# Macaron transformer layer: expert feed-forward, causal grouped-query attention, expert feed-forward

A Trainium2 kernel in raw Bass, and a series of changes to it. Each change is traced through the code, then its result is given.

The kernel runs a mixture-of-experts feed-forward block, causal grouped-query attention and a second feed-forward block over 4096 tokens, with hand-placed semaphores ordering its engines. Attention walks 16 units, one per batch and key head; in 12 steps the PE scores the current unit, ACT takes exponentials, the PE multiplies by the values, and 38 score pieces for the next unit's row maxima are computed in between. Pieces, maxima transposes and output transposes share PSUM banks 0 to 2 through `Ring`: the PE and the DVE each count items, `a_in` says that an item is filled and `a_out` that it has been read, so both must use one order. The negated maxima pass through `wb`, a PE transpose and `wt` into rows `WROW:K2` of `qs`, written by Pool (`a_wp`) and the DVE (`a_wr`). By the Trainium skill's page "PSUM — Partial Sum Buffer", an increment attached to an engine instruction fires on its completion, matmuls complete in program order, and the ScalarE, VectorE and GpSimd queues are strict FIFO.

## The inputs

The reference program's inputs, by name, type and shape:

~~~text
L0_attn_qkv: float32 [4, 1024, 128]
L0_attn_Wq: float32 [128, 128]
L0_attn_bq: float32 [128]
L0_attn_Wk: float32 [128, 32]
L0_attn_bk: float32 [32]
L0_attn_Wv: float32 [128, 32]
L0_attn_bv: float32 [32]
L0_attn_Wo: float32 [128, 128]
L0_attn_bo: float32 [128]
L0_attn_slopes: float32 [16]
L0_ffn_gate_w: float32 [8, 128]
L0_ffn_lb_bias: float32 [8]
L0_ffn_expert_gate_w: float32 [8, 64, 128]
L0_ffn_expert_up_w: float32 [8, 64, 128]
L0_ffn_expert_down_w: float32 [8, 128, 64]
L0_ffn_shared_gate_w: float32 [128, 128]
L0_ffn_shared_up_w: float32 [128, 128]
L0_ffn_shared_down_w: float32 [128, 128]
~~~

## The kernel

This version passes the check below. Parts that the changes do not touch are left out, as marked.

~~~python
from collections import namedtuple
from contextlib import ExitStack
import concourse.bass as bass
from concourse import mybir
F32 = mybir.dt.float32
BF16 = mybir.dt.bfloat16
ALU = mybir.AluOpType
ACT = mybir.ActivationFunctionType
AX = mybir.AxisListType
P = 128
BATCH, SEQ, DM = 4, 1024, 128
TILES = BATCH * SEQ // P
GT = 4
GN = GT * P
GROUPS = TILES // GT
HEADS, KVH, DH = 16, 4, 8
HPG = HEADS // KVH
UNITS = BATCH * KVH
EXPERTS, INTER = 8, 64
HT = (EXPERTS * INTER + 2 * INTER) // P
MT = EXPERTS * INTER // P
EPS = 1e-5
QSCALE = float(DH) ** -0.5
BIAS_ROWS = 15
PROD = 16
RUNS = [(0, 3), (1, 2), (2, 1)]
PARTS = sum(n for _, n in RUNS)
PRODS = DH * PARTS
K1 = 96
WROW = 96
K2 = WROW + 2 * HPG
LOADS = 3
STORES = 2 * len(RUNS)
HALF = 512
QT = HALF // P
STEPS = [(j, kt) for j in range(2) for kt in range(QT * (j + 1))]
NSTEP = len(STEPS)
NEXP = NSTEP * HPG
def pass1_pieces():
    out = []
    for t in range(SEQ // P):
        w = P * (t % QT + 1)
        per = {1: 4, 2: 2, 3: 1, 4: 1}[t % QT + 1]
        for h in range(0, HPG, per):
            out.append((t, h, per, HALF * (t // QT), w, True))
        if t >= QT:
            out += [(t, h, 1, 0, HALF, False) for h in range(HPG)]
    return out
PIECES = pass1_pieces()
NP1 = len(PIECES)
FIRST_HALF = sum(t < QT for t, *_ in PIECES)
PER_STEP = [3, 3, 2, 2, 4, 4, 4, 4, 4, 4, 3, 1]
assert sum(PER_STEP) == NP1 and len(PER_STEP) == NSTEP and NP1 % 2 == 0 and NEXP % 3 == 0
STEP_START = [sum(PER_STEP[:s]) for s in range(NSTEP)]
RING, SBANK, OBANK = 3, 3, 7
START_ITEMS = NP1 + 1
UNIT_ITEMS = NP1 + 4
POOL_HEADS = [range(HPG), range(HPG // 2, HPG)]
START_T = HPG + 10
W1_STEP = 0
OT1_STEP = 2
OT0_STEP = 7
W0_STEP = 7
FFN_SEMS = ("ve", "rs", "xn", "T", "xT", "xA", "gl", "lg", "sig", "sel", "mT", "mk", "G", "U", "sg", "h", "tot", "tops",
            "wds", "Y", "yT", "T2", "x", "ch_up", "ch_down", "ve2", "rs2", "xn2", "Tb", "xTb", "Q", "K", "V", "qf",
            "kf", "pq", "pk", "ch_k", "v", "dw0", "dw1", "out")
FfnSems = namedtuple("FfnSems", FFN_SEMS)
def after(eng, sem, value):
    if not isinstance(value, int) or value > 0:
        eng.wait_ge(sem, value)
class Chain:
    def __init__(self, eng, sem):
        self.eng, self.sem = eng, sem
        self.base, self.n = 0, 0
    def at(self, base):
        self.base, self.n = base, 0
    def link(self, ins):
        self.n += 1
        ins.then_inc(self.sem, 1)
        self.eng.wait_ge(self.sem, self.base + self.n)
class Ring:
    def __init__(self):
        self.base, self.bank0, self.n = 0, 0, 0
    def unit(self, i, first):
        before = START_ITEMS if first else START_ITEMS - 1 + UNIT_ITEMS * i
        self.base, self.n = before, 0
        self.bank0 = (START_ITEMS if first else START_ITEMS - 1) % RING
    def take(self):
        at = self.bank0 + self.n, self.base + self.n
        self.n += 1
        return at[0] % RING, at[1]
assert UNIT_ITEMS % RING == 0
def over_groups(eng, body):
    body(0, 0, True, False)
    body(1, 1, False, False)
    body(2, 0, False, False)
    with eng.Fori(1, (GROUPS - 2) // 2) as r:
        body(2 * r + 1, 1, False, False)
        body(2 * r + 2, 0, False, False)
    body(GROUPS - 1, 1, False, True)
def over_units(eng, body):
    body(0, 0, True, False)
    with eng.Fori(0, (UNITS - 2) // 2) as r:
        body(2 * r + 1, 1, False, False)
        body(2 * r + 2, 0, False, False)
    body(UNITS - 1, 1, False, True)
def macaron(nc, dram, out):
    ctx = ExitStack()
    with ctx:
        def sb(name, shape, dt=F32):
            return ctx.enter_context(nc.sbuf_tensor(name, shape, dt))
        def sem(name):
            return ctx.enter_context(nc.semaphore(name))
        ps = ctx.enter_context(nc.psum_tensor("ps", [P, 8, 512], F32))
        q_scr = nc.dram_tensor("q_scr", [BATCH, HEADS * DH, PARTS, SEQ], BF16, kind="Internal").ap()
        k_scr = nc.dram_tensor("k_scr", [BATCH, KVH * DH, PARTS, SEQ], BF16, kind="Internal").ap()
        bias_scr = nc.dram_tensor("bias_scr", [HEADS, BIAS_ROWS + 1, SEQ], BF16, kind="Internal").ap()
        q_units = q_scr.rearrange("b (g h d) r n -> (b g) h (d r) n", g=KVH, h=HPG)
        k_units = k_scr.rearrange("b (g d) r n -> (b g) (d r) n", g=KVH)
        c128 = sb("c128", [P, 3 * P + HPG + EXPERTS])
        ident = c128[:, 0:P]
        onehot = c128[:, 3 * P:3 * P + HPG]
        rank = c128[:, 3 * P + HPG:3 * P + HPG + EXPERTS]
        cb = sb("cb", [P, 3 * P], BF16)
        ident_b, mask_qk, mask_kq = cb[:, 0:P], cb[:, P:2 * P], cb[:, 2 * P:3 * P]
        krows = sb("krows", [BIAS_ROWS + 1, SEQ])
        qpos = sb("qpos", [HEADS, SEQ])
        esel_f = sb("esel_f", [EXPERTS, MT * P])
        esel = sb("esel", [EXPERTS, MT * P], BF16)
        ones = sb("ones", [P, P])
        mhalf = sb("mhalf", [P, GT])
# ... lines 132 to 144 left out
        bo = sb("bo", [P, P])
        slope = sb("slope", [HEADS, 8])
        sparts = sb("sparts", [HEADS, 3], BF16)
        x = sb("x", [P, TILES, P])
        h_all = sb("h_all", [P, GROUPS, HT, GN])
        stats = sb("stats", [P, 2, GT, 6])
        mv = sb("mv", [P, 2, GT, 2])
        ve = sb("ve", [P, 2, GT])
        rstd = sb("rstd", [P, 2, GT])
        idle = sb("idle", [P, 2])
        xn = sb("xn", [P, GT, P])
        xnT = sb("xnT", [P, 2, GN])
        sg = sb("sg", [P, 2, GN])
        routed = sb("routed", [P, TILES, 2, EXPERTS])
        unsel = sb("unsel", [P, TILES, EXPERTS], BF16)
        unsel_g = sb("unsel_g", [P, 2, GT, EXPERTS], BF16)
        maskT = sb("maskT", [EXPERTS, 2, GN], BF16)
        tot = sb("tot", [P, 2, EXPERTS])
        wmean = sb("wmean", [P, 3, EXPERTS])
# ... lines 164 to 168 left out
        qp = sb("qp", [P, 2, 3, GN], BF16)
        kp = sb("kp", [KVH * DH, 2, 3, GN], BF16)
        v_all = sb("v_all", [P, UNITS, SEQ // P, DH])
        qs = sb("qs", [P, 2, HPG, SEQ], BF16)
        ks = sb("ks", [P, 2, SEQ], BF16)
        vb = sb("vb", [P, 2, SEQ // P, 32])
        mx = sb("mx", [P, 2, 2, QT, HPG])
        mm_ = sb("mm_", [P, QT, HPG])
        wb = sb("wb", [P, QT, 2 * HPG], BF16)
        wt = sb("wt", [P, 2, HALF], BF16)
        osb = sb("osb", [P, 2, HALF])
        rden = sb("rden", [P, QT * HPG])
        attn = sb("attn", [P, UNITS, SEQ // P, HPG * DH])
        pr = h_all[:, 0:3, 0:HPG, :]
        SW = TILES * EXPERTS
        choice = h_all[:, GROUPS - 1, 0:MT, :].rearrange("p a n -> p (a n)")
        lg, sc, *pick = [choice[:, n * SW:n * SW + SW].rearrange("p (t e) -> p t e", e=EXPERTS) for n in range(7)]
        top = [choice[:, 7 * SW + n * TILES:7 * SW + n * TILES + TILES] for n in range(7)]
        xnT_all = qs[:, :, :, :].rearrange("p a h n -> p (a h n)").bitcast(F32).rearrange("p (c n) -> p c n", n=GN)
        at_rows = attn[0:HEADS].rearrange("p u t e -> p (u t e)").bitcast(BF16)\
            .rearrange("p (r n) -> p r n", n=SEQ)
        h_rows = h_all[0:HEADS, GROUPS - 2, 0:MT, :].rearrange("p a n -> p (a n)").bitcast(BF16)\
            .rearrange("p (r n) -> p r n", n=SEQ)
        bias_st = [h_rows, at_rows[:, 0:4, :], at_rows[:, 4:8, :]]
        bias_f = h_all[0:HEADS, GROUPS - 1, 0:2, :].rearrange("p a n -> p (a n)")
        bias_r = h_all[0:HEADS, GROUPS - 1, 2:4, :].rearrange("p a n -> p (a n)")
        small_loads = [(c128, "c128"), (gate_w, "gate_w"), (lb, "lb"), (esel_f, "esel"), (slope[:, 0:1], "slopes"),
                       (qpos, "qpos")]
        ffn_loads = [(wg, "wg"), (wu, "wu")]
# ... lines 198 to 212 left out
        def ffn_sems(n):
            return FfnSems(*[sem(f"f{n}_{name}") for name in FFN_SEMS])
        f1, f2 = ffn_sems(1), ffn_sems(2)
        a_ld = [[sem("a_ld_first_even"), sem("a_ld_first_odd")], [sem("a_ld_second_even"), sem("a_ld_second_odd")]]
        a_vb = sem("a_vb")
        a_in = sem("a_in")
        a_out = sem("a_out")
        a_w = sem("a_w")
        a_wc = sem("a_wc")
        a_wp = sem("a_wp")
        a_wr = sem("a_wr")
        a_sc = sem("a_sc")
        a_ex = sem("a_ex")
        a_pv = sem("a_pv")
        a_ov = sem("a_ov")
        a_on = sem("a_on")
        a_ch = sem("a_ch")
        o_an, o_T, o_aT, o_y, o_x, o_bo = (sem(f"o_{n}") for n in ("an", "T", "aT", "y", "x", "bo"))
        block = ctx.enter_context(nc.Block())
        def xt(c):
            return x[:, bass.ds(c * GT, GT), :]
        def bank(b):
            return ps[:, b, :]
        @block.sync
        def _(sp):
            xd = dram["x"].rearrange("(c t p) f -> c p t f", t=GT, p=P)
            def load(names, s):
                for dst, name in names:
                    sp.dma_start(dst[tuple(slice(None) for _ in dst.shape)], dram[name]).then_inc(s, 16)
            sp.dma_start(x[:, 0:GT, :], xd[0]).then_inc(s_x0, 16)
            load(small_loads, s_small)
# ... lines 244 to 258 left out
            def store_parts(c, b, half):
# ... lines 260 to 265 left out
                for part, products in RUNS:
                    sp.dma_start(q_scr[b, :, r:r + products, n],
                                 qp[:, par, part, None, :].broadcast_to([P, products, GN])).then_inc(dw, 16)
                    sp.dma_start(k_scr[b, :, r:r + products, n], kp[:, par, 0:products]).then_inc(dw, 16)
                    r += products
            def load_stack(i, par, g, half):
                s = a_ld[half][par]
                n = slice(half * HALF, half * HALF + HALF)
                sp.dma_start(qs[0:BIAS_ROWS + 1, par, :, n],
                             bias_scr[HPG * g:HPG * g + HPG, :, n].rearrange("h r n -> r h n")).then_inc(s, 16)
                sp.dma_start(ks[PROD:PROD + PRODS, par, n], k_units[i, :, n]).then_inc(s, 16)
                sp.dma_start(qs[PROD:PROD + PRODS, par, :, n],
                             q_units[i, :, :, n].rearrange("h m n -> m h n")).then_inc(s, 16)
# ... lines 279 to 293 left out
            def reload(i, g):
                sp.wait_ge(a_pv, NSTEP * (i - 2) + 2 * QT)
                load_stack(i, g % 2, g, 0)
                sp.wait_ge(a_pv, NSTEP * (i - 1))
                load_stack(i, g % 2, g, 1)
# ... lines 299 to 303 left out
            od = out.rearrange("(c t p) f -> c p t f", t=GT, p=P)
            with sp.Fori(0, GROUPS) as c:
                sp.wait_ge(f2.x, c + 1)
                sp.dma_start(od[c], xt(c)).then_inc(f2.out, 16)
            sp.wait_ge(f2.out, 16 * GROUPS)
        @block.gpsimd
        def _(pool):
            pool.memset(mhalf[:, :], -0.5)
            pool.memset(ones[:, :], 1.0)
            pool.memset(vb[:, :, :, :], 0.0).then_inc(s_init, 1)
            pool.wait_ge(s_init, 1)
            pool.memset(vb[:, :, :, DH:DH + 1], 1.0).then_inc(s_init, 1)
            def clear_keys():
                pool.wait_ge(s_init, 2)
                pool.memset(ks[:, :, :], 0.0).then_inc(s_kz, 1)
                pool.wait_ge(s_kz, 1)
                pool.memset(ks[WROW:P, :, :], 1.0).then_inc(s_kz, 1)
                pool.wait_ge(s_kz, 2)
            def rsqrt(c, par, ve_sem, xn_sem, rs_sem):
                pool.wait_ge(ve_sem, c + 1)
                after(pool, xn_sem, c - 1)
                pool.tensor_tensor(rstd[:, par, :], ve[:, par, :], mhalf[:, :], ALU.pow).then_inc(rs_sem, 1)
                pool.wait_ge(rs_sem, c + 1)
            def split(c, par):
                pool.wait_ge(f1.kf, c + 1)
                pool.tensor_tensor(kres, kf[:, :], kp[:, par, 0, :], ALU.subtract)
                pool.tensor_tensor(kp[:, par, 1, :], kf[:, :], kp[:, par, 0, :], ALU.subtract).then_inc(f1.ch_k, 1)
                pool.wait_ge(f1.ch_k, c + 1)
                pool.tensor_tensor(kp[:, par, 2, :], kres, kp[:, par, 1, :], ALU.subtract).then_inc(f1.pk, 1)
                pool.wait_ge(f1.pk, c + 1)
            def clear_queries(k):
                rows = qs[64:96, :, :, :].rearrange("p a h n -> p (a h) n")
                pool.memset(rows[:, 2 * k:2 * k + 2, :], 0.0).then_inc(s_zero, 1)
                pool.wait_ge(s_zero, k + 1)
            def down_body(c, par, first, last):
                rsqrt(c, par, f1.ve2, f1.xn2, f1.rs2)
                if not first:
                    split(c - 1, 1 - par)
                if isinstance(c, int):
                    clear_queries(3 if last else c)
            over_groups(pool, lambda c, par, first, last: rsqrt(c, par, f1.ve, f1.xn, f1.rs))
            clear_keys()
            pool.wait_ge(f1.U, HT * GROUPS)
            over_groups(pool, down_body)
            split(GROUPS - 1, 1)
            pool.wait_ge(s_late, 16 * len(late_loads))
            pool.wait_ge(f1.rs2, GROUPS)
            pool.wait_ge(f1.xn2, GROUPS)
            pool.tensor_tensor(x[:, :, :], x[:, :, :], bo[:, None, :].broadcast_to([P, TILES, P]), ALU.add)\
                .then_inc(o_bo, 1)
            pool.wait_ge(o_bo, 1)
            def write_rows(i, par, j):
                pool.wait_ge(a_wc, 2 * i + j + 1)
                for h in POOL_HEADS[j]:
                    ins = pool.tensor_tensor(qs[WROW:K2, par, h, HALF * j:HALF * j + HALF], wt[WROW:K2, j, :],
                                             onehot[WROW:K2, h:h + 1].broadcast_to([K2 - WROW, HALF]), ALU.mult)
                ins.then_inc(a_wp, 1)
            def rows_body(i, par, first, last):
                write_rows(i, par, 1)
                if not last:
                    write_rows(i + 1, 1 - par, 0)
            write_rows(0, 0, 0)
            over_units(pool, rows_body)
            pool.wait_ge(a_wp, 2 * UNITS)
            over_groups(pool, lambda c, par, first, last: rsqrt(c, par, f2.ve, f2.xn, f2.rs))
        @block.scalar
        def _(act):
            copy = ACT.Copy
            act.wait_ge(s_small, 16 * len(small_loads))
            act.activation(cb[:, :], c128[:, 0:3 * P], copy).then_inc(s_cb, 1)
            act.activation(esel[:, :], esel_f[:, :], copy).then_inc(s_cb, 1)
            def stack_constants():
                act.wait_ge(s_late, 16 * len(late_loads))
                act.activation(bqs[:, :], bq[:, :], copy, scale=QSCALE).then_inc(s_cb, 1)
                act.wait_ge(s_kz, 1)
                act.activation(ks[0:BIAS_ROWS + 1, 0, :], krows[:, :], copy)
                act.activation(ks[0:BIAS_ROWS + 1, 1, :], krows[:, :], copy).then_inc(s_ks0, 1)
                act.wait_ge(s_cb, 3)
            def ffn_up(f):
                def silu(k, b):
                    act.wait_ge(f.G, k + 1)
                    after(act, f.h, k - 1)
                    act.activation(sg[:, b, :], bank(3 + b), ACT.Silu).then_inc(f.sg, 1)
                def front(c, par, first, last):
                    act.wait_ge(f.T, c + 1)
                    after(act, f.U, c - 1)
                    act.activation(xnT[:, par, :], bank(7 * par), copy).then_inc(f.xT, 1)
                    act.activation(xnT_all[:, c, :], bank(7 * par), copy).then_inc(f.xA, 1)
                    if not first:
                        silu(c - 1, 1 - par)
                def mask_T(c, par):
                    act.wait_ge(f.mT, c + 1)
                    after(act, f.G, 0 if isinstance(c, int) and c < 2 else GROUPS + MT * (c - 1))
                    act.activation(maskT[:, par, :], ps[0:EXPERTS, 2, 0:GN // 2].bitcast(BF16), copy)\
                       .then_inc(f.mk, 1)
                def routed_tiles(c, par, first, last):
                    for n in range(MT):
                        silu(GROUPS + MT * c + n, n % 2)
                        if n == 2 and not last:
                            mask_T(c + 1, 1 - par)
                over_groups(act, front)
# ... lines 405 to 409 left out
            def ffn_down(f, qkv):
                def y_T(c, par):
                    act.wait_ge(f.Y, c + 1)
                    after(act, f.T2, c - 1)
                    act.activation(yT[:, par, :], bank(par), copy).then_inc(f.yT, 1)
                def xn_T(c, par):
                    act.wait_ge(f.Tb, c + 1)
                    after(act, f.V, c - 1)
                    act.activation(xnT[:, par, :], bank(4), copy).then_inc(f.xTb, 1)
                def qk(c, par):
                    act.wait_ge(f.Q, c + 1)
# ... lines 421 to 427 left out
                    act.activation(kp[:, par, 0, :], ps[0:KVH * DH, 6, :], ACT.Identity, bias=bk[:, 0:1])
                    act.activation(kf[:, :], ps[0:KVH * DH, 6, :], ACT.Identity, bias=bk[:, 0:1]).then_inc(f.kf, 1)
                def body(c, par, first, last):
                    if not last:
                        y_T(c + 1, 1 - par)
                    if qkv and not first:
                        xn_T(c - 1, 1 - par)
                        qk(c - 1, 1 - par)
# ... lines 436 to 440 left out
            def out_evac(i, j):
                act.wait_ge(a_pv, NSTEP * i + (QT if j == 0 else NSTEP))
                after(act, a_on, 2 * i + j - 1)
                act.activation(osb[:, j, :], bank(OBANK), copy).then_inc(a_ov, 1)
            def attention():
                def body(i, par, first, last):
                    for s, (j, kt) in enumerate(STEPS):
                        lo = max(0, kt - QT * j) * P
                        after(act, a_pv, NSTEP * i + s - 2)
                        for h in range(HPG):
                            m = HPG * s + h
                            act.wait_ge(a_sc, NEXP * i + m + 1)
                            act.activation(pr[:, s % 3, h, lo:HALF], ps[:, SBANK + m % 4, lo:HALF], ACT.Exp)\
                               .then_inc(a_ex, 1)
                        if s == 0 and not first:
                            out_evac(i - 1, 1)
                        if s == QT:
                            out_evac(i, 0)
                over_units(act, body)
                out_evac(UNITS - 1, 1)
            def out_proj():
                def body(c, par, first, last):
                    act.wait_ge(o_T, c + 1)
                    after(act, o_y, c - 1)
                    act.activation(yT[:, par, :], bank(par), copy).then_inc(o_aT, 1)
                over_groups(act, body)
            ffn_up(f1)
# ... lines 468 to 474 left out
        def _(dve):
            V = ALU
# ... lines 477 to 487 left out
            def bias_rows(ch, part):
# ... lines 489 to 494 left out
                dve.tensor_scalar(st[:, 0, :], qpos[:, :], 0.0, slope[:, 4 + part:5 + part],
                                  V.mult, V.subtract).then_inc(s_bst, 1)
            def ln_stats(c, par, ch, s_ve):
                dve.memset(idle[:, 0:1], 0.0)
                for t in range(GT):
                    ins = dve.bn_stats(stats[:, par, t, :], x[:, c * GT + t, :])
                ch.link(ins)
                dve.memset(idle[:, 1:2], 0.0)
                for t in range(GT):
                    ins = dve.bn_aggr(mv[:, par, t, :], stats[:, par, t, :])
                ch.link(ins)
                dve.tensor_scalar(ve[:, par, :], mv[:, par, :, 1], EPS, None, V.add).then_inc(s_ve, 1)
            def ln_apply(c, par, s_rs, s_T, s_xn):
                after(dve, s_T, c)
                dve.wait_ge(s_rs, c + 1)
                for t in range(GT):
                    ins = dve.tensor_scalar(xn[:, t, :], x[:, c * GT + t, :], mv[:, par, t, 0:1],
                                            rstd[:, par, t:t + 1], V.subtract, V.mult)
                ins.then_inc(s_xn, 1)
            def ffn_up(f, load_sem):
                ch = Chain(dve, f.ch_up)
                LN_LINKS, TOP_LINKS = 2, 18
                def hidden(k, b, c, tile):
                    dve.wait_ge(f.U, k + 1)
                    dve.wait_ge(f.sg, k + 1)
                    dve.tensor_tensor(h_all[:, c, tile, :], bank(5 + b), sg[:, b, :], V.mult).then_inc(f.h, 1)
                def statistics(c, par):
                    ch.at(LN_LINKS * c)
                    if load_sem is not None:
                        dve.wait_ge(load_sem, 16 * c + 16)
                    ln_stats(c, par, ch, f.ve)
                def finish(c, par):
                    dve.wait_ge(f.gl, c + 1)
                    dve.tensor_tensor(lg[:, bass.ds(c * GT, GT), :],
                                      ps[:, 1 + par, 0:GT * EXPERTS].rearrange("p (t e) -> p t e", t=GT),
                                      lb[:, None, :].broadcast_to([P, GT, EXPERTS]), V.add).then_inc(f.lg, 1)
                    hidden(c, par, c, MT)
                def front(c, par, first, last):
                    if not last:
                        statistics(c + 1, 1 - par)
                    ln_apply(c, par, f.rs, f.T, f.xn)
                    if not isinstance(c, int) or c >= 2:
                        finish(c - 2, par)
# ... lines 538 to 540 left out
                def wide(a):
                    return a[:, :, None].broadcast_to([P, TILES, EXPERTS])
                def first_max(scores, m, r, sel):
                    ch.link(dve.tensor_reduce(m, scores, AX.X, V.max))
                    ch.link(dve.tensor_tensor(eq, scores, wide(m), V.is_equal))
                    ch.link(dve.tensor_tensor(eq, eq, rk, V.mult))
                    ch.link(dve.tensor_reduce(r, eq, AX.X, V.max))
                    ch.link(dve.tensor_tensor(sel, rk, wide(r), V.is_equal))
# ... lines 549 to 557 left out
                def mask(c, par):
                    after(dve, f.mT, c - 1)
                    dve.tensor_copy(unsel_g[:, par, :, :], unsel[:, bass.ds(c * GT, GT), :]).then_inc(f.sel, 1)
# ... lines 561 to 573 left out
                def scale_down():
# ... lines 575 to 585 left out
                    for i in range(MT):
                        dve.tensor_scalar(wds[:, i, :], wd[:, i, :], wrow[:, i:i + 1], None, V.mult)
                    dve.tensor_scalar(wds[:, MT, :], wd[:, MT, :], 0.5, None, V.mult).then_inc(f.wds, 1)
                def routed_tiles(c, par, first, last):
                    first_ffn = load_sem is not None
# ... lines 591 to 609 left out
            def ffn_down(f, qkv):
                ch = Chain(dve, f.ch_down)
                LN_LINKS, SPLIT_LINKS = 2, 2
                LINKS = LN_LINKS + SPLIT_LINKS
                def split(c, par):
                    dve.wait_ge(f.qf, c + 1)
                    ch.link(dve.tensor_tensor(qres, qf[:, :], qp[:, par, 0, :], V.subtract))
                    ch.link(dve.tensor_copy(qp[:, par, 1, :], qres))
                    dve.tensor_tensor(qp[:, par, 2, :], qres, qp[:, par, 1, :], V.subtract).then_inc(f.pq, 1)
                def values(c, b, half):
                    dve.wait_ge(f.V, c + 1)
                    vin = ps[:, 7, 0:GT * KVH * DH].rearrange("p (t g d) -> p g t d", t=GT, g=KVH)
                    vout = v_all[:, bass.ds(KVH * b, KVH), GT * half:GT * half + GT, :]
                    dve.tensor_tensor(vout, vin, bv[:, :].rearrange("p (g d) -> p g d", g=KVH)[:, :, None, :]
                                      .broadcast_to([P, KVH, GT, DH]), V.add).then_inc(f.v, 1)
                def body(c, par, first, last):
                    if qkv and not first:
                        ln_apply(c - 1, 1 - par, f.rs2, f.Tb, f.xn2)
                    dve.wait_ge(f.T2, c + 1)
                    dve.tensor_tensor(xt(c), xt(c), bank(2 + par).rearrange("p (t f) -> p t f", t=GT), V.add)\
                       .then_inc(f.x, 1)
                    if qkv:
                        ch.at(0 if first else LINKS * c - SPLIT_LINKS)
                        dve.wait_ge(f.x, c + 1)
                        ln_stats(c, par, ch, f.ve2)
                        if not first:
                            split(c - 1, 1 - par)
# ... lines 637 to 655 left out
            def attention():
                ch = Chain(dve, a_ch)
                def load_v(i, par):
                    after(dve, a_pv, NSTEP * (i - 1))
                    dve.tensor_copy(vb[:, par, :, 0:DH], v_all[:, i, :, :]).then_inc(a_vb, 1)
                ring = Ring()
                def reduce(n):
                    t, h, per, k0, w, diag = PIECES[n]
                    b, done = ring.take()
                    dve.wait_ge(a_in, done + 1)
                    src = ps[:, b, 0:per * w].rearrange("p (h w) -> p h w", h=per)
                    dve.tensor_reduce(mx[:, t // QT, 0 if diag else 1, t % QT, h:h + per], src, AX.X, V.max)\
                       .then_inc(a_out, 1)
                    return done + 1
                def rows_out(i, par, j):
                    b, done = ring.take()
                    dve.wait_ge(a_in, done + 1)
                    after(dve, a_wp, 2 * i + j - 1)
                    dve.tensor_copy(wt[WROW:K2, j, :], ps[WROW:K2, b, 0:HALF // 2].bitcast(BF16)).then_inc(a_wc, 1)
                    dve.wait_ge(a_wc, 2 * i + j + 1)
                    dve.memset(idle[:, 0:1], 0.0).then_inc(a_out, 1)
                    if j:
                        for h in range(POOL_HEADS[1][0]):
                            ins = dve.tensor_scalar(qs[WROW:K2, par, h, HALF:SEQ], wt[WROW:K2, 1, :],
                                                    onehot[WROW:K2, h:h + 1], None, V.mult)
                        ins.then_inc(a_wr, 1)
                def maxima(i, j, done):
                    dve.wait_ge(a_out, done)
                    m = mx[:, 0, 0]
                    if j:
                        m = mm_[:, :, :]
                        ch.link(dve.tensor_tensor(m, mx[:, 1, 0], mx[:, 1, 1], V.max))
                    after(dve, a_wc, 2 * i + j)
                    ch.link(dve.tensor_scalar(wb[:, :, 0:HPG], m, -1.0, None, V.mult))
                    dve.scalar_tensor_tensor(out=wb[:, :, HPG:2 * HPG], in0=m, scalar=-1.0, in1=wb[:, :, 0:HPG],
                                             op0=V.mult, op1=V.subtract).then_inc(a_w, 1)
                def normalise(i, j):
                    b, done = ring.take()
                    after(dve, a_on, 2 * i + j)
                    dve.wait_ge(a_in, done + 1)
                    o = bank(b).rearrange("p (m e) -> p m e", m=QT * HPG)
                    ch.link(dve.reciprocal(rden[:, :], o[:, :, DH]))
                    dve.tensor_tensor(
                        attn[:, i, QT * j:QT * j + QT, :].rearrange("p t (h d) -> p (t h) d", h=HPG),
                        o[:, :, 0:DH], rden[:, :, None].broadcast_to([P, QT * HPG, DH]), V.mult)\
                       .then_inc(a_on, 1)
                    dve.wait_ge(a_on, 2 * i + j + 1)
                    dve.memset(idle[:, 0:1], 0.0).then_inc(a_out, 1)
                load_v(0, 0)
                for n in range(NP1):
                    done = reduce(n)
                    if n == FIRST_HALF - 1:
                        maxima(0, 0, done)
                    if n == START_T:
                        rows_out(0, 0, 0)
                maxima(0, 1, done)
                START_LINKS = 3
                UNIT_LINKS = 2 + 3
                def body(i, par, first, last):
                    ch.at(START_LINKS + UNIT_LINKS * i - (0 if first else 1))
                    ring.unit(i, first)
                    if not last:
                        load_v(i + 1, 1 - par)
                    for s in range(NSTEP):
                        if not last:
                            for n in range(STEP_START[s], STEP_START[s] + PER_STEP[s]):
                                done = reduce(n)
                                if n == FIRST_HALF - 1:
                                    maxima(i + 1, 0, done)
                        if s == W1_STEP:
                            rows_out(i, par, 1)
                        if s == OT1_STEP and not first:
                            normalise(i - 1, 1)
                        if s == OT0_STEP:
                            normalise(i, 0)
                        if s == W0_STEP and not last:
                            rows_out(i + 1, 1 - par, 0)
                    if not last:
                        maxima(i + 1, 1, done)
                over_units(dve, body)
                normalise(UNITS - 1, 1)
            def out_proj():
                def gather(c, b, half, par):
                    after(dve, o_T, c - 1)
                    src = attn[:, bass.ds(KVH * b, KVH), GT * half:GT * half + GT, :]
                    dve.tensor_copy(sg[:, par, :].rearrange("p (t g e) -> p g t e", t=GT, g=KVH), src)\
                       .then_inc(o_an, 1)
                def residual(c, par):
                    dve.wait_ge(o_y, c + 1)
                    dve.tensor_tensor(xt(c), xt(c), bank(2 + par).rearrange("p (t f) -> p t f", t=GT), V.add)\
                       .then_inc(o_x, 1)
                dve.wait_ge(a_on, 2 * UNITS)
                dve.wait_ge(o_bo, 1)
                gather(0, 0, 0, 0)
# ... lines 750 to 766 left out
        def _(pe):
            def mm(o, l, r, start=True, stop=True):
                return pe.matmul(o, l, r, start=start, stop=stop, skip_group_check=True)
            def turn(src, b):
                for t in range(GT):
                    ins = pe.transpose(ps[:, b, t * P:(t + 1) * P], src(t), ident)
                return ins
            def ffn_up(f):
                def up(k, b, tile, xT, mask):
                    after(pe, f.sg, k - 1)
                    ins = mm(bank(3 + b), wg[:, tile, :], xT, stop=mask is None)
                    if mask is not None:
                        ins = mm(bank(3 + b), esel[:, tile * P:(tile + 1) * P], mask, start=False)
                    ins.then_inc(f.G, 1)
                    after(pe, f.h, k - 1)
                    mm(bank(5 + b), wu[:, tile, :], xT).then_inc(f.U, 1)
# ... lines 783 to 796 left out
                def mask_T(c, par):
                    pe.wait_ge(f.sel, c + 1)
                    after(pe, f.mk, c)
                    o = ps[0:EXPERTS, 2, 0:GN // 2].bitcast(BF16)
                    for t in range(GT):
                        ins = pe.transpose(o[:, t * P:(t + 1) * P], unsel_g[:, par, t, :], ident_b)
                    ins.then_inc(f.mT, 1)
# ... lines 804 to 818 left out
            def ffn_down(f, qkv):
                def down(c, par):
                    after(pe, f.yT, c - 1)
                    for i in range(HT):
                        ins = mm(bank(par), wds[:, i, :], h_all[:, c, i, :], start=(i == 0), stop=(i == HT - 1))
                    ins.then_inc(f.Y, 1)
                def project(c, par):
# ... lines 826 to 828 left out
                    after(pe, f.kf, c)
                    mm(ps[0:KVH * DH, 6, :], wkv[:, 0:KVH * DH], xnT[:, par, :]).then_inc(f.K, 1)
                    after(pe, f.v, c)
                    w = KVH * DH
# ... lines 833 to 835 left out
                def xn_T(c):
                    pe.wait_ge(f.xn2, c + 1)
                    after(pe, f.xTb, c)
                    turn(lambda t: xn[:, t, :], 4).then_inc(f.Tb, 1)
                def body(c, par, first, last):
                    if not last:
                        down(c + 1, 1 - par)
                    if qkv and not first:
                        xn_T(c - 1)
                    pe.wait_ge(f.yT, c + 1)
                    after(pe, f.x, c - 1)
                    turn(lambda t: yT[:, par, t * P:(t + 1) * P], 2 + par).then_inc(f.T2, 1)
                    if qkv and not first:
                        project(c - 1, 1 - par)
                pe.wait_ge(f.wds, 1)
# ... lines 851 to 853 left out
                    xn_T(GROUPS - 1)
                    project(GROUPS - 1, 1)
            ring = Ring()
            def slot():
                b, done = ring.take()
                after(pe, a_out, done - RING + 1)
                return b
            def piece(n, par):
                t, h0, per, k0, w, diag = PIECES[n]
                b = slot()
                for k in range(per):
                    ins = mm(ps[:, b, k * w:k * w + w], qs[0:K1, par, h0 + k, t * P:(t + 1) * P],
                             ks[0:K1, par, k0:k0 + w], stop=not diag)
                    if diag:
                        ins = mm(ps[:, b, k * w + w - P:k * w + w], ident_b, mask_qk, start=False)
                ins.then_inc(a_in, 1)
            def maxima_T(i, j):
                b = slot()
                pe.wait_ge(a_w, 2 * i + j + 1)
                o = ps[WROW:K2, b, 0:HALF // 2].bitcast(BF16)
                for t in range(QT):
                    ins = pe.transpose(o[:, t * P:(t + 1) * P], wb[:, t, :], ident_b)
                ins.then_inc(a_in, 1)
            def out_T(i, j):
                b = slot()
                pe.wait_ge(a_ov, 2 * i + j + 1)
                turn(lambda t: osb[:, j, t * P:(t + 1) * P], b).then_inc(a_in, 1)
            def score(i, s, h, par):
                j, kt = STEPS[s]
                m = HPG * s + h
                lo = max(0, kt - QT * j) * P
                diag = kt >= QT * j
                after(pe, a_ex, NEXP * i + m - 3)
                b = SBANK + m % 4
                ins = mm(ps[:, b, lo:HALF], ks[0:K2, par, kt * P:(kt + 1) * P],
                         qs[0:K2, par, h, HALF * j + lo:HALF * j + HALF], stop=not diag)
                if diag:
                    ins = mm(ps[:, b, lo:lo + P], ident_b, mask_kq, start=False)
                ins.then_inc(a_sc, 1)
            def times_v(i, s, par):
                j, kt = STEPS[s]
                lo = max(0, kt - QT * j) * P
                last = kt == QT * (j + 1) - 1
                pe.wait_ge(a_ex, NEXP * i + HPG * (s + 1))
                if kt == 0:
                    after(pe, a_ov, 2 * i + j)
                for h in range(HPG):
                    ins = mm(ps[32 * h:32 * h + 32, OBANK, lo:HALF], vb[:, par, kt, :], pr[:, s % 3, h, lo:HALF],
                             start=(kt == 0), stop=last)
                ins.then_inc(a_pv, 1)
            def attention():
                def next_stack(i, par, half):
                    pe.wait_ge(a_ld[half][1 - par], 8 * LOADS * (i + 3 if par else i + 2))
                for half in range(2):
                    pe.wait_ge(a_ld[half][0], 16 * LOADS)
                pe.wait_ge(s_zero, 4)
                pe.wait_ge(f1.kf, GROUPS)
                pe.wait_ge(f1.v, GROUPS)
                pe.wait_ge(s_ks0, 1)
                for n in range(NP1):
                    piece(n, 0)
                    if n == START_T:
                        maxima_T(0, 0)
                pe.wait_ge(a_wp, 1)
                for h in range(HPG):
                    score(0, 0, h, 0)
                def body(i, par, first, last):
                    ring.unit(i, first)
                    pe.wait_ge(a_vb, i + 1)
                    for s in range(NSTEP):
                        todo = [] if last else list(range(STEP_START[s], STEP_START[s] + PER_STEP[s]))
                        if s + 1 == QT:
                            pe.wait_ge(a_wp, 2 * i + 2)
                            pe.wait_ge(a_wr, i + 1)
                        if s + 1 == NSTEP and not last:
                            pe.wait_ge(a_wp, 2 * i + 3)
                        if 0 in todo:
                            next_stack(i, par, 0)
                        for h in range(HPG):
                            if h < len(todo) and todo[h] == FIRST_HALF:
                                next_stack(i, par, 1)
                            if s + 1 < NSTEP:
                                score(i, s + 1, h, par)
                            elif not last:
                                score(i + 1, 0, h, 1 - par)
                            if h < len(todo):
                                piece(todo[h], 1 - par)
                        times_v(i, s, par)
                        if s == W1_STEP:
                            maxima_T(i, 1)
                        if s == OT1_STEP and not first:
                            out_T(i - 1, 1)
                        if s == OT0_STEP:
                            out_T(i, 0)
                        if s == W0_STEP and not last:
                            maxima_T(i + 1, 0)
                over_units(pe, body)
                out_T(UNITS - 1, 1)
            def out_proj():
                def body(c, par, first, last):
                    pe.wait_ge(o_an, c + 1)
                    after(pe, o_aT, c - 1)
                    turn(lambda t: sg[:, par, t * P:(t + 1) * P], par).then_inc(o_T, 1)
                    pe.wait_ge(o_aT, c + 1)
                    after(pe, o_x, c - 1)
                    for t in range(GT):
                        ins = mm(ps[:, 2 + par, t * P:(t + 1) * P], yT[:, par, t * P:(t + 1) * P], wo[:, :])
                    ins.then_inc(o_y, 1)
# ... lines 962 to 972 left out
def kernel(L0_attn_qkv, L0_attn_Wq, L0_attn_bq, L0_attn_Wk, L0_attn_bk, L0_attn_Wv, L0_attn_bv, L0_attn_Wo,
# ... lines 974 to 978 left out
    def arr(a):
        return np.ascontiguousarray(np.asarray(a))
# ... lines 981 to 997 left out
    def up(experts, shared):
        w = np.concatenate([arr(experts).reshape(EXPERTS * INTER, DM), arr(shared)], 0)
        return arr(w.T.reshape(DM, HT, P))
# ... lines 1001 to 1019 left out
    dram = {n: nc.dram_tensor(f"in_{n}", a.shape, F32, kind="ExternalInput").ap() for n, a in data.items()}
    out = nc.dram_tensor("out", (BATCH * SEQ, DM), F32, kind="ExternalOutput").ap()
# ... lines 1022 to 1025 left out
~~~

## The check

Each version is built for the chip and then run in the instruction-level simulator with its race detector on. The run must end, and the outputs must be finite and agree with the reference within bounds. A version can fail by a data race (a PSUM bank conflict among them), a semaphore race, a deadlock, NaN or inf, wrong values, a read of memory that it has not written, or a refusal by the build. The simulator fills memory that was never written with NaN and refuses most reads of bytes that still belong to an earlier tile.

## Change 1, to the kernel above

~~~diff
--- before.py
+++ after.py
@@ -20,6 +20,7 @@
 HT = (EXPERTS * INTER + 2 * INTER) // P
 MT = EXPERTS * INTER // P
 EPS = 1e-5
+LOWEST = -3e38
 QSCALE = float(DH) ** -0.5
 BIAS_ROWS = 15
 PROD = 16
@@ -49,7 +50,7 @@
 PIECES = pass1_pieces()
 NP1 = len(PIECES)
 FIRST_HALF = sum(t < QT for t, *_ in PIECES)
-PER_STEP = [3, 3, 2, 2, 4, 4, 4, 4, 4, 4, 3, 1]
+PER_STEP = [4, 3, 2, 2, 4, 4, 4, 4, 4, 4, 1, 2]
 assert sum(PER_STEP) == NP1 and len(PER_STEP) == NSTEP and NP1 % 2 == 0 and NEXP % 3 == 0
 STEP_START = [sum(PER_STEP[:s]) for s in range(NSTEP)]
 RING, SBANK, OBANK = 3, 3, 7
@@ -119,6 +120,7 @@
         k_units = k_scr.rearrange("b (g d) r n -> (b g) (d r) n", g=KVH)
         c128 = sb("c128", [P, 3 * P + HPG + EXPERTS])
         ident = c128[:, 0:P]
+        mask_w = sb("mask_w", [P, HALF])
         onehot = c128[:, 3 * P:3 * P + HPG]
         rank = c128[:, 3 * P + HPG:3 * P + HPG + EXPERTS]
         cb = sb("cb", [P, 3 * P], BF16)
@@ -151,7 +153,7 @@
         mv = sb("mv", [P, 2, GT, 2])
         ve = sb("ve", [P, 2, GT])
         rstd = sb("rstd", [P, 2, GT])
-        idle = sb("idle", [P, 2])
+        idle = sb("idle", [P, 4 + HPG])
         xn = sb("xn", [P, GT, P])
         xnT = sb("xnT", [P, 2, GN])
         sg = sb("sg", [P, 2, GN])
@@ -180,6 +182,8 @@
         rden = sb("rden", [P, QT * HPG])
         attn = sb("attn", [P, UNITS, SEQ // P, HPG * DH])
         pr = h_all[:, 0:3, 0:HPG, :]
+        masked = h_all[:, 3, 0:HPG // 2, :].rearrange("p a n -> p (a n)").bitcast(BF16)\
+            .rearrange("p (a n) -> p a n", n=HALF)
         SW = TILES * EXPERTS
         choice = h_all[:, GROUPS - 1, 0:MT, :].rearrange("p a n -> p (a n)")
         lg, sc, *pick = [choice[:, n * SW:n * SW + SW].rearrange("p (t e) -> p t e", e=EXPERTS) for n in range(7)]
@@ -310,6 +314,7 @@
         def _(pool):
             pool.memset(mhalf[:, :], -0.5)
             pool.memset(ones[:, :], 1.0)
+            pool.memset(mask_w[:, 0:HALF - P], 0.0)
             pool.memset(vb[:, :, :, :], 0.0).then_inc(s_init, 1)
             pool.wait_ge(s_init, 1)
             pool.memset(vb[:, :, :, DH:DH + 1], 1.0).then_inc(s_init, 1)
@@ -371,6 +376,7 @@
             copy = ACT.Copy
             act.wait_ge(s_small, 16 * len(small_loads))
             act.activation(cb[:, :], c128[:, 0:3 * P], copy).then_inc(s_cb, 1)
+            act.activation(mask_w[:, HALF - P:HALF], c128[:, P:2 * P], copy)
             act.activation(esel[:, :], esel_f[:, :], copy).then_inc(s_cb, 1)
             def stack_constants():
                 act.wait_ge(s_late, 16 * len(late_loads))
@@ -663,9 +669,16 @@
                     t, h, per, k0, w, diag = PIECES[n]
                     b, done = ring.take()
                     dve.wait_ge(a_in, done + 1)
-                    src = ps[:, b, 0:per * w].rearrange("p (h w) -> p h w", h=per)
-                    dve.tensor_reduce(mx[:, t // QT, 0 if diag else 1, t % QT, h:h + per], src, AX.X, V.max)\
-                       .then_inc(a_out, 1)
+                    m = mx[:, t // QT, 0 if diag else 1, t % QT, h:h + per]
+                    if diag and per == 1:
+                        dve.wait_ge(a_out, done - 3)
+                        dve.memset(idle[:, 4 + h:5 + h], 0.0)
+                        dve.tensor_tensor_reduce(out=masked[:, h, 0:w], in0=ps[:, b, 0:w],
+                                                 in1=mask_w[:, HALF - w:HALF], scale=1.0, scalar=LOWEST,
+                                                 op0=V.add, op1=V.max, accum_out=m).then_inc(a_out, 1)
+                    else:
+                        src = ps[:, b, 0:per * w].rearrange("p (h w) -> p h w", h=per)
+                        dve.tensor_reduce(m, src, AX.X, V.max).then_inc(a_out, 1)
                     return done + 1
                 def rows_out(i, par, j):
                     b, done = ring.take()
@@ -860,6 +873,7 @@
                 return b
             def piece(n, par):
                 t, h0, per, k0, w, diag = PIECES[n]
+                diag = diag and per > 1
                 b = slot()
                 for k in range(per):
                     ins = mm(ps[:, b, k * w:k * w + w], qs[0:K1, par, h0 + k, t * P:(t + 1) * P],
~~~

The causal mask of single-head diagonal pieces moves from a PE matmul to a DVE `tensor_tensor_reduce` that adds `mask_w` and writes `masked`, and `PER_STEP` is redistributed. Two things are to be checked: whether both parts of `mask_w` are written and ordered before the DVE reads them, and whether the `a_out` wait at `done - 3` orders successive writes of one `masked` row.

Pool's `memset` writes columns 0 to 383 of `mask_w`, and ACT's `activation` writes 384 to 511. A Pool core starts its next instruction after its share of the last, and an instruction completes when all eight cores are done (the Trainium skill, "GPSIMD Engine Reference"), so the later `s_zero` increments follow the memset. ACT's FIFO queue puts `s_ks0` behind its copy. The PE waits for `s_zero` 4 and `s_ks0` 1 before `piece(n, 0)`, and `reduce` waits for that piece's `a_in`. Every column is written before the DVE reads it, and the last 128 carry the triangle that the PE used to add.

Row `h` of `masked` is written by pieces 3 to 6, 7 to 10, 22 to 25 and 30 to 33. Two pieces of equal `h` are at least four items apart. Each item adds one to `a_out`, so `done - 3` covers item `done - 4`, the nearest possible earlier writer.

`PER_STEP` sums to 38 with no count above `HPG`, and piece 11 opens step 4, behind `next_stack(i, par, 1)`.

Verdict: it passes the check.

Result: the version passed the check.

## Change 2, to the kernel above

~~~diff
--- before.py
+++ after.py
@@ -55,12 +55,10 @@
 RING, SBANK, OBANK = 3, 3, 7
 START_ITEMS = NP1 + 1
 UNIT_ITEMS = NP1 + 4
-POOL_HEADS = [range(HPG), range(HPG // 2, HPG)]
-START_T = HPG + 10
-W1_STEP = 0
+W1_STEP = 1
 OT1_STEP = 2
 OT0_STEP = 7
-W0_STEP = 7
+W0_STEP = 9
 FFN_SEMS = ("ve", "rs", "xn", "T", "xT", "xA", "gl", "lg", "sig", "sel", "mT", "mk", "G", "U", "sg", "h", "tot", "tops",
             "wds", "Y", "yT", "T2", "x", "ch_up", "ch_down", "ve2", "rs2", "xn2", "Tb", "xTb", "Q", "K", "V", "qf",
             "kf", "pq", "pk", "ch_k", "v", "dw0", "dw1", "out")
@@ -175,7 +173,7 @@
         mx = sb("mx", [P, 2, 2, QT, HPG])
         mm_ = sb("mm_", [P, QT, HPG])
         wb = sb("wb", [P, QT, 2 * HPG], BF16)
-        wt = sb("wt", [P, 2, HALF], BF16)
+        wt = sb("wt", [P, HALF], BF16)
         osb = sb("osb", [P, 2, HALF])
         rden = sb("rden", [P, QT * HPG])
         attn = sb("attn", [P, UNITS, SEQ // P, HPG * DH])
@@ -352,19 +350,6 @@
             pool.tensor_tensor(x[:, :, :], x[:, :, :], bo[:, None, :].broadcast_to([P, TILES, P]), ALU.add)\
                 .then_inc(o_bo, 1)
             pool.wait_ge(o_bo, 1)
-            def write_rows(i, par, j):
-                pool.wait_ge(a_wc, 2 * i + j + 1)
-                for h in POOL_HEADS[j]:
-                    ins = pool.tensor_tensor(qs[WROW:K2, par, h, HALF * j:HALF * j + HALF], wt[WROW:K2, j, :],
-                                             onehot[WROW:K2, h:h + 1].broadcast_to([K2 - WROW, HALF]), ALU.mult)
-                ins.then_inc(a_wp, 1)
-            def rows_body(i, par, first, last):
-                write_rows(i, par, 1)
-                if not last:
-                    write_rows(i + 1, 1 - par, 0)
-            write_rows(0, 0, 0)
-            over_units(pool, rows_body)
-            pool.wait_ge(a_wp, 2 * UNITS)
             over_groups(pool, lambda c, par, first, last: rsqrt(c, par, f2.ve, f2.xn, f2.rs))
         @block.scalar
         def _(act):
@@ -670,15 +655,14 @@
                 def rows_out(i, par, j):
                     b, done = ring.take()
                     dve.wait_ge(a_in, done + 1)
-                    after(dve, a_wp, 2 * i + j - 1)
-                    dve.tensor_copy(wt[WROW:K2, j, :], ps[WROW:K2, b, 0:HALF // 2].bitcast(BF16)).then_inc(a_wc, 1)
+                    after(dve, a_wr, 2 * i + j)
+                    dve.tensor_copy(wt[WROW:K2, :], ps[WROW:K2, b, 0:HALF // 2].bitcast(BF16)).then_inc(a_wc, 1)
                     dve.wait_ge(a_wc, 2 * i + j + 1)
                     dve.memset(idle[:, 0:1], 0.0).then_inc(a_out, 1)
-                    if j:
-                        for h in range(POOL_HEADS[1][0]):
-                            ins = dve.tensor_scalar(qs[WROW:K2, par, h, HALF:SEQ], wt[WROW:K2, 1, :],
-                                                    onehot[WROW:K2, h:h + 1], None, V.mult)
-                        ins.then_inc(a_wr, 1)
+                    for h in range(HPG):
+                        ins = dve.tensor_scalar(qs[WROW:K2, par, h, HALF * j:HALF * j + HALF], wt[WROW:K2, :],
+                                                onehot[WROW:K2, h:h + 1], None, V.mult)
+                    ins.then_inc(a_wr, 1)
                 def maxima(i, j, done):
                     dve.wait_ge(a_out, done)
                     m = mx[:, 0, 0]
@@ -706,8 +690,7 @@
                     done = reduce(n)
                     if n == FIRST_HALF - 1:
                         maxima(0, 0, done)
-                    if n == START_T:
-                        rows_out(0, 0, 0)
+                rows_out(0, 0, 0)
                 maxima(0, 1, done)
                 START_LINKS = 3
                 UNIT_LINKS = 2 + 3
@@ -912,9 +895,8 @@
                 pe.wait_ge(s_ks0, 1)
                 for n in range(NP1):
                     piece(n, 0)
-                    if n == START_T:
-                        maxima_T(0, 0)
-                pe.wait_ge(a_wp, 1)
+                maxima_T(0, 0)
+                pe.wait_ge(a_wr, 1)
                 for h in range(HPG):
                     score(0, 0, h, 0)
                 def body(i, par, first, last):
@@ -923,10 +905,9 @@
                     for s in range(NSTEP):
                         todo = [] if last else list(range(STEP_START[s], STEP_START[s] + PER_STEP[s]))
                         if s + 1 == QT:
-                            pe.wait_ge(a_wp, 2 * i + 2)
-                            pe.wait_ge(a_wr, i + 1)
+                            pe.wait_ge(a_wr, 2 * i + 2)
                         if s + 1 == NSTEP and not last:
-                            pe.wait_ge(a_wp, 2 * i + 3)
+                            pe.wait_ge(a_wr, 2 * i + 3)
                         if 0 in todo:
                             next_stack(i, par, 0)
                         for h in range(HPG):
~~~

The writing of the maxima rows into `qs` moves wholly from Pool to DVE, with one `wt` buffer, `a_wr` counted per half, and later transposes. Two things are to be checked: whether the PE's `a_wr` waits cover the rows of `qs` that each `score` reads, and whether `rows_out` and `maxima_T` keep the same place in the `Ring` order on both engines.

Each `rows_out` call writes heads 0 to 3 of one half and then adds one to `a_wr`, so the call for `(i, j)` brings it to 2i + j + 1. The PE waits for 1 before unit 0's first scores, for 2i + 2 at step 3, which issues the first `score` with `j` equal to 1, and for 2i + 3 at step 11 before `score(i + 1, 0, h, 1 - par)`. Each count belongs to the call that wrote the rows read. Those calls stand at steps 1 and 9, before the waits, so the counts are reached. The single `wt` is refilled only after `a_wr` 2i + j, when its earlier readers are done.

In the opening run both engines place `maxima_T(0, 0)` and `rows_out(0, 0, 0)` at item 38, behind the 38 pieces. In a middle unit both take a step's pieces first and then the calls at steps 1, 2, 7 and 9, which makes 42, equal to `UNIT_ITEMS`.

`maxima(i + 1, 0, done)` follows piece 10 in step 4 and waits for `a_wc` 2i + 2, given in step 1 after `maxima_T(i, 1)` read `wb`.

Verdict: it passes the check.

Result: the version passed the check.

## Change 3, on top of change 2

~~~diff
--- before.py
+++ after.py
@@ -20,6 +20,7 @@
 HT = (EXPERTS * INTER + 2 * INTER) // P
 MT = EXPERTS * INTER // P
 EPS = 1e-5
+LOWEST = -3e38
 QSCALE = float(DH) ** -0.5
 BIAS_ROWS = 15
 PROD = 16
@@ -55,10 +56,12 @@
 RING, SBANK, OBANK = 3, 3, 7
 START_ITEMS = NP1 + 1
 UNIT_ITEMS = NP1 + 4
-W1_STEP = 1
+POOL_HEADS = [range(HPG), range(HPG // 2, HPG)]
+START_T = HPG + 10
+W1_STEP = 0
 OT1_STEP = 2
 OT0_STEP = 7
-W0_STEP = 9
+W0_STEP = 7
 FFN_SEMS = ("ve", "rs", "xn", "T", "xT", "xA", "gl", "lg", "sig", "sel", "mT", "mk", "G", "U", "sg", "h", "tot", "tops",
             "wds", "Y", "yT", "T2", "x", "ch_up", "ch_down", "ve2", "rs2", "xn2", "Tb", "xTb", "Q", "K", "V", "qf",
             "kf", "pq", "pk", "ch_k", "v", "dw0", "dw1", "out")
@@ -117,6 +120,7 @@
         k_units = k_scr.rearrange("b (g d) r n -> (b g) (d r) n", g=KVH)
         c128 = sb("c128", [P, 3 * P + HPG + EXPERTS])
         ident = c128[:, 0:P]
+        mask_w = sb("mask_w", [P, HALF])
         onehot = c128[:, 3 * P:3 * P + HPG]
         rank = c128[:, 3 * P + HPG:3 * P + HPG + EXPERTS]
         cb = sb("cb", [P, 3 * P], BF16)
@@ -178,6 +182,8 @@
         rden = sb("rden", [P, QT * HPG])
         attn = sb("attn", [P, UNITS, SEQ // P, HPG * DH])
         pr = h_all[:, 0:3, 0:HPG, :]
+        masked = h_all[:, 3, 0:HPG // 2, :].rearrange("p a n -> p (a n)").bitcast(BF16)\
+            .rearrange("p (a n) -> p a n", n=HALF)
         SW = TILES * EXPERTS
         choice = h_all[:, GROUPS - 1, 0:MT, :].rearrange("p a n -> p (a n)")
         lg, sc, *pick = [choice[:, n * SW:n * SW + SW].rearrange("p (t e) -> p t e", e=EXPERTS) for n in range(7)]
@@ -690,7 +696,8 @@
                     done = reduce(n)
                     if n == FIRST_HALF - 1:
                         maxima(0, 0, done)
-                rows_out(0, 0, 0)
+                    if n == START_T:
+                        rows_out(0, 0, 0)
                 maxima(0, 1, done)
                 START_LINKS = 3
                 UNIT_LINKS = 2 + 3
@@ -843,6 +850,7 @@
                 return b
             def piece(n, par):
                 t, h0, per, k0, w, diag = PIECES[n]
+                diag = diag and per > 1
                 b = slot()
                 for k in range(per):
                     ins = mm(ps[:, b, k * w:k * w + w], qs[0:K1, par, h0 + k, t * P:(t + 1) * P],
~~~

The earlier step constants return, the DVE calls `rows_out(0, 0, 0)` at `START_T`, `mask_w` and `masked` are declared, and `piece` omits the mask matmul for single-head diagonal pieces. Two things are to be checked: whether the maxima of those pieces remain usable for the softmax, and whether `rows_out(0, 0, 0)` takes the `Ring` slot that `maxima_T(0, 0)` fills.

A single-head diagonal piece now runs with `diag` false, and `reduce` still takes the maximum over all `w` columns. That maximum includes later keys, so it is at least the masked one. `score` still adds `mask_kq`, so a larger maximum scales all weights of a query by one factor, which, short of underflow, `normalise` divides out through the ones column of `vb`. It cannot make `ACT.Exp` overflow.

In the version it starts from, the PE calls `maxima_T(0, 0)` after its loop over `NP1` pieces, and the diff leaves that call alone: pieces 0 to 37 are items 0 to 37 and the transpose is item 38. The DVE now calls `rows_out(0, 0, 0)` behind `reduce(14)`, at item 15 in bank 0. Its `a_in` count of 16 is met by `piece(15)`, which leaves 512 fp32 scores.

`rows_out` reads `ps[WROW:K2, b, 0:HALF // 2].bitcast(BF16)`, 8 by 512 values, half of them low mantissa bits of scores. Some show an all-ones exponent field, so the copy into `wt` meets NaN. This comes in the opening run, before any unmasked maximum reaches a softmax.

Verdict: it produces NaN or inf.

Result: the version produced NaN or inf.

~~~text
NonfiniteError: ps has 8 nan elements, 0.1953125%
~~~

## Change 4, on top of change 1

~~~diff
--- before.py
+++ after.py
@@ -50,7 +50,7 @@
 PIECES = pass1_pieces()
 NP1 = len(PIECES)
 FIRST_HALF = sum(t < QT for t, *_ in PIECES)
-PER_STEP = [4, 3, 2, 2, 4, 4, 4, 4, 4, 4, 1, 2]
+PER_STEP = [4, 4, 2, 1, 4, 4, 4, 4, 4, 4, 2, 1]
 assert sum(PER_STEP) == NP1 and len(PER_STEP) == NSTEP and NP1 % 2 == 0 and NEXP % 3 == 0
 STEP_START = [sum(PER_STEP[:s]) for s in range(NSTEP)]
 RING, SBANK, OBANK = 3, 3, 7
~~~

`PER_STEP` is redistributed: the second step gains a piece, the fourth loses one, and the last two counts are exchanged. Two things are to be checked: whether each step's pieces are issued by the PE and reduced by the DVE in the same `Ring` order, and whether `maxima(i + 1, 0, done)` rewrites `wb` only after `maxima_T(i, 1)` has read it.

The counts sum to 38 and none exceeds `HPG`, so the PE's loop over four heads issues every piece of each step. The interleaved `score` calls use banks 3 to 6 and take no ring item. In a middle unit both engines number alike: step 0 holds pieces 0 to 3 as items 0 to 3, and the `W1_STEP` call is item 4. Steps 1 and 2 hold items 5 to 10, the `OT1_STEP` call is item 11, and piece 10 in step 3 is item 12. Steps 4 to 7 fill 13 to 28, the two calls at step 7 take 29 and 30, and pieces 27 to 37 take 31 to 41. That is 42 items, equal to `UNIT_ITEMS`.

`maxima(i + 1, 0, done)` comes behind `reduce(10)` in step 3 and waits for `a_wc` 2i + 2 before its first write of `wb`. Only `rows_out(i, par, 1)` in step 0 brings `a_wc` to that count, and it first waits for the `a_in` increment on the last transpose of `maxima_T(i, 1)`. PE transposes are matmuls and complete in program order, so all four have read `wb` by then.

Verdict: it passes the check.

Result: the version passed the check.

## Change 5, to the kernel above

~~~diff
--- before.py
+++ after.py
@@ -923,10 +923,9 @@
                     for s in range(NSTEP):
                         todo = [] if last else list(range(STEP_START[s], STEP_START[s] + PER_STEP[s]))
                         if s + 1 == QT:
-                            pe.wait_ge(a_wp, 2 * i + 2)
-                            pe.wait_ge(a_wr, i + 1)
+                            pe.wait_ge(a_wr, 2 * i + 2)
                         if s + 1 == NSTEP and not last:
-                            pe.wait_ge(a_wp, 2 * i + 3)
+                            pe.wait_ge(a_wr, 2 * i + 3)
                         if 0 in todo:
                             next_stack(i, par, 0)
                         for h in range(HPG):
~~~

In the PE's unit body the waits on `a_wp` before the second-half and next-unit scores are replaced by waits on `a_wr` with counts of two per unit. Two things are to be checked: whether the increments of `a_wr` in `rows_out` reach the counts awaited, and whether Pool's `write_rows` is still ordered before the `score` matmuls that read its rows of `qs`.

`rows_out` adds to `a_wr` only under `if j:`, once per unit, so `a_wr` is i + 1 after unit i's call. At `s + 1 == QT` in unit 0 the PE now waits for 2. `rows_out(0, 0, 1)` at step 0 has given 1, and the next increment belongs to `rows_out(1, 1, 1)` in the DVE's unit 1.

By the end of step 2 the PE has filled 39 opening items, 8 pieces and `maxima_T(0, 1)`, so `a_in` stands at 48. The DVE's `reduce(8)` in step 3 waits for 49, which only the PE behind its wait can give. ACT has had 16 scores and waits for `a_sc` 17. Pool waits for `a_wc` 3 from a `rows_out` at step 7. The PE needs the DVE's unit 1, and the DVE needs the PE's step 3: the circle is closed.

At the second place the direct order is gone. Pool writes heads 2 and 3 of the second half and all heads of the first, and `rows_out(i, par, 1)` itself waits for no more than `a_wp` 2i, which counts none of unit i's Pool writes. The PE stops before its first second-half `score`, so the deadlock is met first.

Verdict: it deadlocks.

Result: the version deadlocked.

~~~text
DeadlockException: Deadlock detected!
simulate(): machine quiescent with 17 timeline(s) still parked — deadlock:
  core 0 I-220: parked on SemWait { wait: SyncWait { sync_type: semaphore, id: 210, ant_name: Some("a_pv"), wait_mode: sem_ge_imm, wait_value: Some(8), wait_reg: None }, receive_overhead_ns: 0 }
  core 0 I-2965: parked on SemWait { wait: SyncWait { sync_type: semaphore, id: 202, ant_name: Some("a_in"), wait_mode: sem_ge_imm, wait_value: Some(49), wait_reg: None }, receive_overhead_ns: 7 }
  core 0 I-2967: parked on DeviceAcquire { device: Engine { engine: DVE, component: WAIT_STAGE }, role: OTHER, parts: DeviceParts { mask: 65535, mode: 0 } }
  core 0 I-2969: parked on DeviceAcquire { device: Engine { engine: DVE, component: WAIT_STAGE }, role: OTHER, parts: DeviceParts { mask: 65535, mode: 0 } }
[cut]
~~~
